# A change to a kernel

A Trainium2 kernel in Tile for eight cores. Each change is traced through the code before it is run; then its result is given, and at the end why.

## The inputs

From the reference program:

~~~python
kernel_name = 'mk_decoder_postln_d1_seqx_r8_ec508d'
~~~

The reference program's inputs, by name, type and shape, before any split over the cores:

~~~text
x: bfloat16 [32, 128, 128]
ctx_1024: bfloat16 [32, 77, 128]
mask_1x1xSxS2_fk1: bfloat16 [1, 1, 128, 77]
L0_attn_w_qkv: bfloat16 [128, 3072]
L0_attn_w_gates: bfloat16 [128, 16]
L0_attn_w_out: bfloat16 [1024, 128]
L0_xattn_wq: bfloat16 [128, 128]
L0_xattn_bq: bfloat16 [128]
L0_xattn_wk: bfloat16 [128, 128]
L0_xattn_bk: bfloat16 [128]
L0_xattn_wv: bfloat16 [128, 128]
L0_xattn_bv: bfloat16 [128]
L0_xattn_wo: bfloat16 [128, 128]
L0_xattn_bo: bfloat16 [128]
L0_ffn_Wr: bfloat16 [128, 8]
L0_ffn_W1: bfloat16 [8, 128, 512]
L0_ffn_b1: bfloat16 [8, 512]
L0_ffn_W2: bfloat16 [8, 512, 128]
L0_ffn_b2: bfloat16 [8, 128]
~~~

## The kernel

This version passes the check below. Lines that stand in the diff are not repeated here, as marked.

~~~python
from concourse import bass, mybir
from concourse.masks import make_identity
F32 = mybir.dt.float32
F16 = mybir.dt.float16
BF16 = mybir.dt.bfloat16
ALU = mybir.AluOpType
ACT = mybir.ActivationFunctionType
AX = mybir.AxisListType
B, S, D, H, DH = 4, 128, 128, 16, 64
SK = 77
E, F = 8, 512
# ... lines 12 to 24 stand in the diff
    k.x = cp.tile([128, B, D], BF16, name="x")
    q1.dma_start(out=k.x[:], in_=ins["x"].rearrange("b s d -> s b d"))
    k.wqkv = cp.tile([128, 3, H * DH], BF16, name="wqkv")
    w = ins["L0_attn_w_qkv"].rearrange("d (t e) -> d t e", t=3)
    q2.dma_start(out=k.wqkv[:, 0:2, 0:512], in_=w[:, 0:2, 0:512])
    q1.dma_start(out=k.wqkv[:, 0:2, 512:1024], in_=w[:, 0:2, 512:1024])
    q2.dma_start(out=k.wqkv[:, 2, :], in_=w[:, 2, :])
    k.wg = cp.tile([128, H], BF16, name="wg")
    q1.dma_start(out=k.wg[:], in_=ins["L0_attn_w_gates"][:, :])
    k.ctx = cp.tile([SK, B, D], BF16, name="ctx")
    q1.dma_start(out=k.ctx[:], in_=ins["ctx_1024"].rearrange("b s d -> s b d"))
    k.wx = {}
    for n in ("wk", "wv", "wq", "wo"):
        k.wx[n] = cp.tile([128, 128], BF16, name="x" + n)
        q1.dma_start(out=k.wx[n][:], in_=ins["L0_xattn_" + n][:, :])
    k.bx = {}
    for n in ("bk", "bq"):
        k.bx[n] = cp.tile([128, 1], BF16, name="x" + n)
        q1.dma_start(out=k.bx[n][:], in_=ins["L0_xattn_" + n].rearrange("(d o) -> d o", o=1))
    for n in ("bv", "bo"):
        k.bx[n] = cp.tile([128, 128], BF16, name="x" + n)
        nc.gpsimd.memset(k.bx[n][:], 0.0)
        q1.dma_start(out=k.bx[n][0:1, :], in_=ins["L0_xattn_" + n].rearrange("(o d) -> o d", o=1))
    k.mask = cp.tile([128, SK], BF16, name="mask")
    q1.dma_start(out=k.mask[:], in_=ins["mask_1x1xSxS2_fk1"][0, 0, :, :])
    k.wo = cp.tile([128, 8, D], BF16, name="wo")
    q1.dma_start(out=k.wo[:], in_=ins["L0_attn_w_out"].rearrange("(c p) f -> p c f", p=128))
    k.wr = cp.tile([128, E], BF16, name="wr")
    q1.dma_start(out=k.wr[:], in_=ins["L0_ffn_Wr"][:, :])
    k.b1 = cp.tile([128, F], BF16, name="b1")
    nc.gpsimd.memset(k.b1[:], 0.0)
    q1.dma_start(out=k.b1[0:E, :], in_=ins["L0_ffn_b1"][:, :])
    k.b2 = cp.tile([128, D], BF16, name="b2")
    nc.gpsimd.memset(k.b2[:], 0.0)
    q1.dma_start(out=k.b2[0:E, :], in_=ins["L0_ffn_b2"][:, :])
    k.w1 = cp.tile([128, E, F], BF16, name="w1")
    for i in range(2):
        q1.dma_start(out=k.w1[:, 4 * i:4 * i + 4], in_=ins["L0_ffn_W1"][4 * i:4 * i + 4].rearrange("e d f -> d e f"))
    k.w2 = cp.tile([128, F // 128, E, D], BF16, name="w2")
    for c in range(4):
        q1.dma_start(out=k.w2[:, c], in_=ins["L0_ffn_W2"][:, 128 * c:128 * c + 128, :].rearrange("e p d -> p e d"))
def constants(k, cp):
    nc = k.nc
    g = nc.gpsimd
    k.warm = cp.tile([128, 512], BF16, name="warm")
    nc.vector.memset(k.warm[:], 0.0)
    k.ident = cp.tile([128, 128], BF16, name="ident")
    make_identity(nc, k.ident[:])
    k.tri = cp.tile([128, 64], BF16, name="tri")
    g.memset(k.tri[:], 1.0)
# ... lines 75 to 85 stand in the diff
    k.vm = cp.tile([SK, B * H, XD + 1], BF16, name="vm")
    nc.vector.memset(k.vm[:, :, XD:XD + 1], 1.0)
    k.ones = cp.tile([128, 128], BF16, name="ones")
# ... lines 89 to 95 stand in the diff
    for e in range(E):
        nc.vector.memset(k.desc[:, e:e + 1], float(E - e))
    k.maskj = cp.tile([128, 4], F32, name="maskj")
    t = cp.tile([128, 4, 4], F32, name="hsel")
    tv = t[:].rearrange("p g j -> p (g j)")
    g.memset(tv, 1.0)
    g.affine_select(out=tv, in_=tv, compare_op=ALU.is_ge, fill=0.0, base=0, pattern=[[-8, 16]], channel_multiplier=1)
    g.affine_select(out=tv, in_=tv, compare_op=ALU.is_ge, fill=0.0, base=7, pattern=[[8, 16]], channel_multiplier=-1)
    g.tensor_tensor(t[:, 0:2, :], t[:, 0:2, :], t[:, 2:4, :], ALU.add)
# ... lines 105 to 386 stand in the diff
        for b in range(B):
            nc.sync.dma_start(out=o[b], in_=every[b][:])
~~~

## The check

Each version is built for the chip and then run in the instruction-level simulator with its race detector on. The run must end, and the outputs must be finite and agree with the reference within bounds. A version can fail by a data race, a semaphore race, a deadlock, NaN or inf, wrong values, a read of memory that it has not written, or a refusal by the build. The simulator fills memory that was never written with NaN and refuses most reads of bytes that still belong to an earlier tile. Tile gives a tile its slot at its first write; tiles of one tag take their slots in the order in which the code first writes them, while other ready work may be reordered; a deadlock over slots is found when the kernel is built. The race detector takes semaphore waits and drains, with what follows from them, as order. Queue order serves between TensorE's matmuls and transposes, except in the row-tile case below; on another engine it does not order a compute instruction's write after an earlier compute instruction's read, whatever the distance. It also counts as data races, when nothing orders them, two engines on one PSUM bank and 32-partition quadrant, reads included; two matmuls from different row tiles of one tiling mode into one bank and quadrant; and two Pool instructions in which different Q7 cores both read or both write the same 16 partitions, the cores being counted from each operand's start partition. A wait on an engine's compute instruction covers its earlier compute instructions. Most reads of SBUF or PSUM bytes last written under another tensor's name are refused, padding included.

## Change 1, to the kernel above

~~~diff
--- before.py
+++ after.py
@@ -12,13 +12,128 @@
 EPS = 1e-5
 SOFTCAP = 50.0
 XD = 8
-START = (2, 5, 9, 13)
-CTX = 6
 def input_shard_spec():
     ax = ("core_a", "core_b", "hbm")
     return {"x": (ax, None, None), "ctx_1024": (ax, None, None)}
 class K:
     pass
+LAT = {"PE": 0.20, "ACT": 0.20, "DVE": 0.20, "POOL": 0.12, "DMA": 0.0}
+SAME = {"PE": 0.0, "ACT": 0.15, "DVE": 0.125, "POOL": 0.1}
+ENGINES = ("PE", "ACT", "DVE", "POOL")
+BIAS = 2.0
+NPAIR, NSINGLE = 3, 2
+TABLE = 1.28
+GELU = ([], [], [], [])
+class Op:
+    pass
+class Plan:
+    def __init__(self):
+        self.ops, self.wr, self.rd, self.tiles = [], {}, {}, []
+    def tile(self, kind, dtype=F32):
+        t = Op()
+        t.kind, t.dtype, t.users, t.slot, t.ap, t.left = kind, dtype, [], None, None, 0
+        self.tiles.append(t)
+        return t
+    def op(self, engs, fn, r=(), w=(), p=(), b=0, table=None, late=()):
+        o = Op()
+        o.late = late
+        o.i, o.engs, o.fn, o.b, o.table, o.p, o.deps, o.succ = len(self.ops), engs, fn, b, table, tuple(p), set(), []
+        for x in r:
+            assert x in self.wr, x
+            o.deps.update(self.wr[x])
+            self.rd.setdefault(x, []).append(o)
+        for x in w:
+            o.deps.update(self.rd.get(x, ()))
+            self.wr.setdefault(x, []).append(o)
+        for t in p:
+            o.deps.update(u for u in t.users if ("PE" in u.engs) != ("PE" in engs))
+            t.users.append(o)
+            t.left += 1
+        self.ops.append(o)
+        return o
+    def have(self, name, at):
+        o = self.op({"DMA": 0.0}, None, w=[name])
+        o.at = at
+    def schedule(self):
+        for o in self.ops:
+            for x in o.late:
+                o.deps.update(self.wr[x])
+            for d in o.deps:
+                d.succ.append(o)
+        order, left = [o for o in self.ops if not o.deps], {o: len(o.deps) for o in self.ops}
+        for o in order:
+            for s in o.succ:
+                left[s] -= 1
+                if not left[s]:
+                    order.append(s)
+        for o in reversed(order):
+            o.bl = min(o.engs.values()) + max([LAT[min(o.engs, key=o.engs.get)] + s.bl for s in o.succ], default=0.0)
+            o.pri = o.bl - BIAS * o.b
+        free = {e: 0.0 for e in ENGINES}
+        slots = {"pair": [0.0] * NPAIR, "single": [0.0] * NSINGLE}
+        loaded, done, ready = "exp", 0, []
+        left = {o: len(o.deps) for o in self.ops}
+        def finish(o):
+            for s in o.succ:
+                left[s] -= 1
+                if not left[s]:
+                    ready.append(s)
+            for t in o.p:
+                t.left -= 1
+                if not t.left:
+                    slots[t.kind][t.slot] = max(u.end + LAT[u.eng] for u in t.users)
+        for o in self.ops:
+            if "DMA" in o.engs:
+                o.start = o.end = o.at
+                o.eng = "DMA"
+                done += 1
+        for o in [o for o in self.ops if "DMA" in o.engs]:
+            finish(o)
+        ready += [o for o in self.ops if not o.deps and "DMA" not in o.engs]
+        while done < len(self.ops):
+            best = None
+            for e in ENGINES:
+                c = []
+                for o in ready:
+                    if e not in o.engs:
+                        continue
+                    est = max([free[e]] + [d.end + (SAME[e] if d.eng == e else LAT[d.eng]) for d in o.deps])
+                    need = [t for t in o.p if t.slot is None]
+                    for kind in ("pair", "single"):
+                        n = sum(t.kind == kind for t in need)
+                        if n:
+                            est = max(est, sorted(slots[kind])[n - 1])
+                    if o.table and o.table != loaded:
+                        est += TABLE
+                    c.append((est, o))
+                if c:
+                    lo = min(x[0] for x in c)
+                    est, o = max((x for x in c if x[0] <= lo + 0.05), key=lambda x: x[1].pri)
+                    if best is None or (est, -o.pri) < (best[0], -best[1].pri):
+                        best = (est, o, e)
+            est, o, e = best
+            assert est < 1e8
+            ready.remove(o)
+            for t in o.p:
+                if t.slot is None:
+                    t.slot = min(range(len(slots[t.kind])), key=lambda s: slots[t.kind][s])
+                    slots[t.kind][t.slot] = 1e9
+            if o.table:
+                loaded = o.table
+            o.start, o.end, o.eng = est, est + o.engs[e], e
+            free[e] = o.end
+            done += 1
+            finish(o)
+        return max(o.end for o in self.ops)
+    def emit(self, pool):
+        for o in sorted((o for o in self.ops if o.fn), key=lambda o: (o.start, o.i)):
+            for t in o.p:
+                if t.ap is None:
+                    if t.kind == "pair":
+                        t.ap = pool.tile([128, 2, 512], F32, name=f"pair{t.slot}")
+                    else:
+                        t.ap = pool.tile([128, 512 if t.dtype == F32 else 1024], t.dtype, name=f"single{t.slot}")
+            o.fn(o.eng)
 def load(k, ins, cp):
     nc = k.nc
     q1, q2, q3 = nc.sync, nc.scalar, nc.gpsimd
@@ -75,11 +190,10 @@
     for i in range(2):
         g.affine_select(out=k.tri[64 * i:64 * i + 64, :], in_=k.tri[64 * i:64 * i + 64, :], compare_op=ALU.is_ge, fill=0.0, base=0,
                         pattern=[[1, 64]], channel_multiplier=-1)
-    k.P = [[[cp.tile([128, 2, 256], BF16, name=f"P{r}{o}{y}") for y in range(2)] for o in range(2)] for r in range(4)]
-    for r in range(4):
+    k.P = [[cp.tile([128, 4, 256], BF16, name=f"P{r}{o}") for o in range(2)] for r in range(B)]
+    for r in range(B):
         for o in range(2):
-            for y in range(2):
-                nc.vector.memset(k.P[r][o][y][:, :, 0:64], 0.0)
+            nc.gpsimd.memset(k.P[r][o][:, :, 0:64], 0.0)
     k.V = [cp.tile([128, 2, 8, 65], BF16, name=f"V{r}") for r in range(4)]
     for r in range(4):
         nc.vector.memset(k.V[r][:, :, :, 64:65], 1.0)
@@ -89,7 +203,7 @@
     nc.vector.memset(k.ones[:], 1.0)
     k.ohT = [cp.tile([128, 128], F16, name=f"ohT{b}") for b in range(B)]
     for b in range(B):
-        g.memset(k.ohT[b][:], 0.0)
+        nc.vector.memset(k.ohT[b][:], 0.0)
     k.mhalf = cp.tile([128, 1], F32, name="mhalf")
     nc.vector.memset(k.mhalf[:], -0.5)
     k.desc = cp.tile([128, E], F32, name="desc")
@@ -105,282 +219,302 @@
     g.tensor_tensor(k.maskj[:], t[:, 0, :], t[:, 1, :], ALU.add)
     k.ident16 = cp.tile([128, 128], F16, name="ident16")
     g.tensor_copy(k.ident16[:], k.ident[:])
-def layernorm(k, wk, src, dst):
+def kernel_plan(k, cp, res, send):
     nc = k.nc
-    st = wk.tile([128, 6], F32, name="ln_st")
-    mv = wk.tile([128, 2], F32, name="ln_mv")
-    y = wk.tile([128, 1], F32, name="ln_y")
-    nc.vector.bn_stats(st[:], src)
-    nc.vector.bn_aggr(mv[:], st[:])
-    nc.vector.tensor_scalar(y[:], mv[:, 1:2], EPS, None, ALU.add)
-    nc.gpsimd.tensor_tensor(y[:], y[:], k.mhalf[:], ALU.pow)
-    nc.vector.tensor_scalar(dst, src, mv[:, 0:1], y[:], ALU.subtract, ALU.mult)
-def copy(k, i, dst, src):
-    if i:
-        k.nc.scalar.activation(dst, src, ACT.Copy)
-    else:
-        k.nc.vector.tensor_copy(dst, src)
-def front(k, cp, mm):
-    nc = k.nc
-    p = mm.tile([128, 512], F32, name="mm")
-    for i in range(6):
-        nc.tensor.matmul(p[:], lhsT=k.warm[:, 0:128], rhs=k.warm[:], start=True, stop=True)
-    tp = mm.tile([128, 1024], BF16, name="mm")
-    for b in range(B):
-        nc.tensor.transpose(tp[:, bass.ts(b, 128)], k.x[:, b, :], k.ident[:])
+    pl = Plan()
+    op, tile = pl.op, pl.tile
+    mmul, vec, pool = nc.tensor.matmul, nc.vector, nc.gpsimd
+    def copy(dst, src, n=512, dt=F32):
+        def fn(e):
+            d, s = dst(), src()
+            if e == "ACT":
+                nc.scalar.activation(d, s, ACT.Copy)
+            else:
+                vec.tensor_copy(d, s)
+        act, dve = 0.06 + n * 0.000833, 0.06 + n * (0.00105 if dt == F32 else 0.00053)
+        return {"ACT": act, "DVE": dve}, fn
+    for name, at in (("x", 2.8), ("qk0", 3.5), ("qk1", 4.3), ("wv", 5.1), ("wg", 5.2), ("ctx", 5.6), ("xwk", 5.8), ("xwv", 6.0), ("xwq", 6.2), ("xwo", 6.4),
+                     ("bk", 7.1), ("bq", 7.5), ("bv", 7.8), ("bo", 8.2), ("mask", 8.8), ("wo", 10.5), ("wr", 10.6), ("b1", 10.7), ("b2", 10.8), ("w1", 13.8), ("w2", 19.8)):
+        pl.have(name, at)
+    def layernorm(b, tag, src, dst, keys, p=()):
+        st = cp.tile([128, 6], F32, name=f"st{tag}{b}")
+        mv = cp.tile([128, 2], F32, name=f"mv{tag}{b}")
+        ve = cp.tile([128, 1], F32, name=f"ve{tag}{b}")
+        y = cp.tile([128, 1], F32, name=f"y{tag}{b}")
+        n = (tag, b)
+        op({"DVE": 0.2}, lambda e: vec.bn_stats(st[:], src()), r=keys, w=[("st",) + n], p=p, b=b)
+        op({"DVE": 0.075}, lambda e: vec.bn_aggr(mv[:], st[:]), r=[("st",) + n], w=[("mv",) + n], b=b)
+        op({"DVE": 0.07}, lambda e: vec.tensor_scalar(ve[:], mv[:, 1:2], EPS, None, ALU.add), r=[("mv",) + n], w=[("ve",) + n], b=b)
+        op({"POOL": 0.51}, lambda e: pool.tensor_tensor(y[:], ve[:], k.mhalf[:], ALU.pow), r=[("ve",) + n], w=[("y",) + n], b=b)
+        op({"DVE": 0.3}, lambda e: vec.tensor_scalar(dst, src(), mv[:, 0:1], y[:], ALU.subtract, ALU.mult), r=[("y",) + n], w=[(tag, b)], p=p, b=b)
+    t0 = tile("single", BF16)
     k.xT = cp.tile([128, B, 128], BF16, name="xT")
-    nc.vector.tensor_copy(k.xT[:].rearrange("p b s -> p (b s)"), tp[:, 0:512])
     xT = k.xT[:].rearrange("p b s -> p (b s)")
-    k.qT, k.kT = [], []
+    def f(e):
+        for b in range(B):
+            nc.tensor.transpose(t0.ap[:, bass.ts(b, 128)], k.x[:, b, :], k.ident[:])
+    op({"PE": 0.43}, f, r=["x"], p=[t0])
+    op(*copy(lambda: xT, lambda: t0.ap[:, 0:512], 512, BF16), w=["xT"], p=[t0])
+    k.qT = [cp.tile([128, B, 128], BF16, name=f"q{c}") for c in range(8)]
+    k.kT = [cp.tile([128, B, 128], BF16, name=f"k{c}") for c in range(8)]
     for c in range(8):
-        for t, lst in ((0, k.qT), (1, k.kT)):
-            p = mm.tile([128, 512], F32, name="mm")
-            nc.tensor.matmul(p[:], lhsT=k.wqkv[:, t, bass.ts(c, 128)], rhs=xT, start=True, stop=True)
-            d = cp.tile([128, B, 128], BF16, name=f"qk{t}{c}")
-            copy(k, t, d[:].rearrange("p b s -> p (b s)"), p[:])
-            lst.append(d)
-        if c % 2:
-            yield
-    p = mm.tile([128, 512], F32, name="mm")
-    for b in range(B):
-        nc.tensor.matmul(p[:, 16 * b:16 * b + 16], lhsT=k.xT[:, b, :], rhs=k.wg[:], start=True, stop=True)
+        t = tile("pair")
+        def f(e, c=c, t=t):
+            for i in range(2):
+                mmul(t.ap[:, i], lhsT=k.wqkv[:, i, bass.ts(c, 128)], rhs=xT, start=True, stop=True)
+        op({"PE": 0.6}, f, r=["xT", "qk%d" % (c // 4)], p=[t], b=c // 4)
+        for i, lst in ((0, k.qT), (1, k.kT)):
+            op(*copy(lambda lst=lst, c=c: lst[c][:].rearrange("p b s -> p (b s)"), lambda t=t, i=i: t.ap[:, i]), w=[("qk", c)], p=[t], b=c // 4)
     k.gt = cp.tile([128, B, H], F32, name="gt")
     gt = k.gt[:].rearrange("p b h -> p (b h)")
-    nc.scalar.activation(gt, p[:, 0:B * H], ACT.Tanh, scale=0.5)
-    nc.gpsimd.tensor_scalar(gt, gt, 1.0, 0.5, ALU.add, ALU.mult)
-def ctx_side(k, cp, mm):
-    nc = k.nc
-    tp = mm.tile([128, 1024], BF16, name="mm")
-    for b in range(B):
-        nc.tensor.transpose(tp[:, b * 80:b * 80 + SK], k.ctx[:, b, :], k.ident[0:SK, 0:SK])
+    tg = tile("single")
+    def f(e):
+        for b in range(B):
+            mmul(tg.ap[:, 16 * b:16 * b + 16], lhsT=k.xT[:, b, :], rhs=k.wg[:], start=True, stop=True)
+    op({"PE": 0.15}, f, r=["xT", "wg"], p=[tg], b=0.5)
+    op({"ACT": 0.12}, lambda e: nc.scalar.activation(gt, tg.ap[:, 0:B * H], ACT.Tanh, scale=0.5), w=["gt0"], p=[tg], b=0.5, table="exp")
+    op({"POOL": 0.2}, lambda e: pool.tensor_scalar(gt, gt, 1.0, 0.5, ALU.add, ALU.mult), r=["gt0"], w=["gt"], b=0.5)
     k.bkf = cp.tile([128, 1], F32, name="bkf")
     k.bqf = cp.tile([128, 1], F32, name="bqf")
-    nc.gpsimd.tensor_copy(k.bkf[:], k.bx["bk"][:])
-    nc.gpsimd.tensor_copy(k.bqf[:], k.bx["bq"][:])
-    nc.tensor.transpose(tp[0:SK, 320:448], k.mask[:], k.ident[:])
+    k.bkm = cp.tile([128, 4], F32, name="bkm")
     k.mb = cp.tile([SK, 1], F32, name="mb")
-    nc.vector.tensor_scalar(k.mb[:], tp[0:SK, 320:321], -1e9, None, ALU.mult)
     cT = cp.tile([128, B, SK], BF16, name="cT")
-    nc.vector.tensor_copy(cT[:], tp[:, 0:320].rearrange("p (b s) -> p b s", b=B)[:, :, 0:SK])
-    p = mm.tile([128, 512], F32, name="mm")
-    nc.tensor.matmul(p[:, 0:B * SK], lhsT=k.wx["wk"][:], rhs=cT[:].rearrange("p b s -> p (b s)"), start=True, stop=True)
-    yield
     k.km = cp.tile([128, 4, B * SK], F16, name="km")
+    op({"POOL": 0.1}, lambda e: pool.tensor_copy(k.bkf[:], k.bx["bk"][:]), r=["bk"], w=["bkf"], b=0.5)
+    op({"POOL": 0.1}, lambda e: pool.tensor_copy(k.bqf[:], k.bx["bq"][:]), r=["bq"], w=["bqf"], b=0.5)
+    op({"POOL": 0.1}, lambda e: pool.tensor_scalar(k.bkm[:], k.maskj[:], k.bkf[:], None, ALU.mult), r=["bkf"], w=["bkm"], b=0.5)
+    tc_ = tile("single", BF16)
+    def f(e):
+        for b in range(B):
+            nc.tensor.transpose(tc_.ap[:, b * 80:b * 80 + SK], k.ctx[:, b, :], k.ident[0:SK, 0:SK])
+    op({"PE": 0.4}, f, r=["ctx"], p=[tc_], b=0.5)
+    op({"DVE": 0.23}, lambda e: vec.tensor_copy(cT[:], tc_.ap[:, 0:320].rearrange("p (b s) -> p b s", b=B)[:, :, 0:SK]), w=["cT"], p=[tc_], b=0.5)
+    tm = tile("single", BF16)
+    op({"PE": 0.15}, lambda e: nc.tensor.transpose(tm.ap[0:SK, 0:128], k.mask[:], k.ident[:]), r=["mask"], p=[tm], b=0.5)
+    op({"DVE": 0.1}, lambda e: vec.tensor_scalar(k.mb[:], tm.ap[0:SK, 0:1], -1e9, None, ALU.mult), w=["mb"], p=[tm], b=0.5)
+    tk = tile("single")
+    op({"PE": 0.2}, lambda e: mmul(tk.ap[:, 0:B * SK], lhsT=k.wx["wk"][:], rhs=cT[:].rearrange("p b s -> p (b s)"), start=True, stop=True), r=["cT", "xwk"], p=[tk], b=0.5)
     for j in range(4):
-        nc.vector.tensor_scalar(k.km[:, j, :], p[:, 0:B * SK], k.bkf[:], k.maskj[:, j:j + 1], ALU.add, ALU.mult)
-    yield
-    p = mm.tile([128, 512], F32, name="mm")
+        def f(e, j=j):
+            if e == "ACT":
+                nc.scalar.activation(k.km[:, j, :], tk.ap[:, 0:B * SK], ACT.Identity, scale=k.maskj[:, j:j + 1], bias=k.bkm[:, j:j + 1])
+            else:
+                vec.tensor_scalar(k.km[:, j, :], tk.ap[:, 0:B * SK], k.bkf[:], k.maskj[:, j:j + 1], ALU.add, ALU.mult)
+        op({"ACT": 0.42, "DVE": 0.51}, f, r=["bkm"], w=["km"], p=[tk], b=0.5)
+    tv = tile("single")
+    def f(e):
+        for b in range(B):
+            mmul(tv.ap[0:SK, bass.ts(b, 128)], lhsT=cT[:, b, :], rhs=k.wx["wv"][:], start=True, stop=False)
+            mmul(tv.ap[0:SK, bass.ts(b, 128)], lhsT=k.ones[:, 0:SK], rhs=k.bx["bv"][:], start=False, stop=True)
+    op({"PE": 0.6}, f, r=["cT", "xwv", "bv"], p=[tv], b=0.5)
+    op(*copy(lambda: k.vm[:, :, 0:XD], lambda: tv.ap[0:SK, :].rearrange("p (u c) -> p u c", c=XD)), w=["vm"], p=[tv], b=0.5)
+    def batch(b):
+        V = k.V[b]
+        wv = k.wqkv[:, 2, :].rearrange("p (g i c) -> p i g c", g=4, i=2)
+        tV = tile("pair")
+        def f(e):
+            for t in range(2):
+                for i in range(2):
+                    mmul(tV.ap[64 * i:64 * i + 64, t].rearrange("p (g c) -> p g c", g=4), lhsT=k.xT[:, b, 64 * t:64 * t + 64], rhs=wv[:, i], start=True, stop=True)
+        op({"PE": 0.6}, f, r=["xT", "wv"], p=[tV], b=b)
+        for t in range(2):
+            op(*copy(lambda t=t: V[:, t, :, 0:64], lambda t=t: tV.ap[:, t].rearrange("p (h d) -> p h d", h=8)), w=[("V", b)], p=[tV], b=b)
+        OT = cp.tile([128, 8, 128], BF16, name=f"OT{b}")
+        for o in range(2):
+            tS = tile("pair")
+            P = k.P[b][o]
+            def f(e, o=o, tS=tS):
+                for g in range(2):
+                    G = 2 * o + g
+                    for hi in range(2):
+                        for y in range(2):
+                            r = slice(64 * y, 64 * y + 64)
+                            base = 192 * g + (0 if hi else 64)
+                            for i in range(2):
+                                c = 2 * G + i
+                                mmul(tS.ap[64 * i:64 * i + 64, y, base:base + (64 if hi else 128)], lhsT=k.kT[c][r, b, 64 * hi:64 * hi + 64],
+                                     rhs=k.qT[c][r, b, 64 * hi:128], start=True, stop=True)
+            op({"PE": 0.5}, f, r=[("qk", 4 * o + c) for c in range(4)], p=[tS], b=b)
+            op({"ACT": 0.69}, lambda e, tS=tS: nc.scalar.activation(tS.ap[:, :, 0:384], tS.ap[:, :, 0:384], ACT.Tanh, scale=DH ** -0.5 / SOFTCAP),
+               w=[("th", b, o)], p=[tS], b=b, table="exp")
+            op({"ACT": 0.72}, lambda e, tS=tS, P=P: nc.scalar.activation(P[:, :, 64:256].rearrange("p (y g) c -> p y g c", y=2), tS.ap[:, :, 0:384].rearrange("p y (g c) -> p y g c", g=2), ACT.Exp, scale=SOFTCAP),
+               r=[("th", b, o)], w=[("P0", b, o)], p=[tS], b=b, table="exp")
+            def f(e, P=P):
+                dg = P[:, :, 64:192].rearrange("p g (f c) -> p g f c", f=2)
+                (vec if e == "DVE" else pool).tensor_tensor(dg, dg, k.tri[:].unsqueeze(1).unsqueeze(1).broadcast_to([128, 4, 2, 64]), ALU.mult)
+            op({"POOL": 1.15, "DVE": 0.36}, f, r=[("P0", b, o)], w=[("P", b, o)], b=b)
+            tO = tile("pair")
+            def f(e, o=o, P=P, tO=tO):
+                for g in range(2):
+                    G = 2 * o + g
+                    for y in range(2):
+                        for hi in range(2):
+                            for i in range(2):
+                                r = slice(64 * i, 64 * i + 64)
+                                u = 65 * (2 * g + y)
+                                mmul(tO.ap[:, i, u:u + 65], lhsT=P[r, 2 * y + g, 128 - 128 * hi:256 - 128 * hi], rhs=V[r, hi, 2 * G + y, :], start=hi == 0, stop=hi == 1)
+            op({"PE": 0.6}, f, r=[("P", b, o), ("V", b)], p=[tO], b=b)
+            rec = k.rec1[:, b, o]
+            rg = cp.tile([128, 2, 4], F32, name=f"rg{b}{o}")
+            On = cp.tile([128, 2, 4, 64], BF16, name=f"On{b}{o}")
+            def Ov(tO=tO):
+                return tO.ap[:, :, 0:260].rearrange("p i (h d) -> p i h d", h=4)
+            op({"DVE": 0.12}, lambda e, rec=rec, Ov=Ov: vec.reciprocal(rec, Ov()[:, :, :, 64]), w=[("rec", b, o)], p=[tO], b=b)
+            op({"DVE": 0.07}, lambda e, rec=rec, rg=rg, o=o: vec.tensor_tensor(
+                rg[:].rearrange("p i (g y) -> p i g y", g=2), k.gt[:, b, 8 * o:8 * o + 8].rearrange("p (g i y) -> p i g y", g=2, i=2),
+                rec.rearrange("p i (g y) -> p i g y", g=2), ALU.mult), r=["gt", ("rec", b, o)], w=[("rg", b, o)], b=b)
+            op({"DVE": 0.61}, lambda e, rg=rg, On=On, Ov=Ov: vec.tensor_tensor(On[:], Ov()[:, :, :, 0:64], rg[:].unsqueeze(3).broadcast_to([128, 2, 4, 64]), ALU.mult),
+               r=[("rg", b, o)], w=[("On", b, o)], p=[tO], b=b)
+            tT = tile("single", BF16)
+            def f(e, On=On, tT=tT):
+                for c in range(4):
+                    nc.tensor.transpose(tT.ap[:, bass.ts(c, 128)], On[:, c // 2, 2 * (c % 2):2 * (c % 2) + 2, :].rearrange("p h d -> p (h d)"), k.ident[:])
+            op({"PE": 0.3}, f, r=[("On", b, o)], p=[tT], b=b)
+            op(*copy(lambda o=o: OT[:, 4 * o:4 * o + 4, :].rearrange("p c q -> p (c q)"), lambda tT=tT: tT.ap[:, 0:512], 512, BF16), w=[("OT", b)], p=[tT], b=b)
+        t1 = tile("single")
+        def f(e):
+            for c in range(8):
+                o, i, g = c // 4, c // 2 % 2, c % 2
+                mmul(t1.ap[:, 0:128], lhsT=OT[:, c, :], rhs=k.wo[:, 2 * (2 * o + g) + i, :], start=c == 0, stop=False)
+            mmul(t1.ap[:, 0:128], lhsT=k.ident[:], rhs=k.x[:, b, :], start=False, stop=True)
+        op({"PE": 0.62}, f, r=[("OT", b), "wo"], p=[t1], b=b)
+        layernorm(b, "x1", lambda: t1.ap[:, 0:128], k.x1[:, b, :], [], [t1])
+        x1T = cp.tile([128, 128], F16, name=f"x1T{b}")
+        xq = cp.tile([128, 128], F16, name=f"xq{b}")
+        ta, tq = tile("single", F16), tile("single")
+        op({"PE": 0.1}, lambda e: nc.tensor.transpose(ta.ap[:, 0:128], k.x1[:, b, :], k.ident16[:]), r=[("x1", b)], p=[ta], b=b)
+        op(*copy(lambda: x1T[:], lambda: ta.ap[:, 0:128], 128, F16), w=[("x1T", b)], p=[ta], b=b)
+        op({"PE": 0.1}, lambda e: mmul(tq.ap[:, 0:128], lhsT=k.wx["wq"][:], rhs=x1T[:], start=True, stop=True), r=[("x1T", b), "xwq"], p=[tq], b=b)
+        def f(e):
+            if e == "ACT":
+                nc.scalar.activation(xq[:], tq.ap[:, 0:128], ACT.Identity, bias=k.bqf[:])
+            else:
+                vec.tensor_scalar(xq[:], tq.ap[:, 0:128], k.bqf[:], None, ALU.add)
+        op({"ACT": 0.26, "DVE": 0.26}, f, r=["bqf"], w=[("xq", b)], p=[tq], b=b)
+        PX = cp.tile([SK, 4, 512], BF16, name=f"PX{b}")
+        ts = [tile("pair") for _ in range(2)]
+        def f(e):
+            for j in range(4):
+                for g in range(4):
+                    r = slice(32 * g, 32 * g + 32)
+                    mmul(ts[g // 2].ap[0:SK, g % 2, bass.ts(j, 128)], lhsT=k.km[r, j, SK * b:SK * b + SK], rhs=xq[r, :], start=True, stop=True, tile_position=(32 * g, 0))
+        op({"PE": 0.55}, f, r=[("xq", b), "km"], p=ts, b=b)
+        for h in range(2):
+            op({"ACT": 1.0}, lambda e, h=h: nc.scalar.activation(PX[:, 2 * h:2 * h + 2, :], ts[h].ap[0:SK], ACT.Exp, scale=XD ** -0.5, bias=k.mb[:]),
+               r=["mb"], w=[("PX", b, h)], p=[ts[h]], b=b, table="exp")
+        tA = tile("single")
+        for h in range(2):
+            def f(e, h=h):
+                for u in range(8 * h, 8 * h + 8):
+                    mmul(tA.ap[:, 9 * u:9 * u + 9], lhsT=PX[:, u // 4, bass.ts(u % 4, 128)], rhs=k.vm[:, H * b + u, :], start=True, stop=True)
+            op({"PE": 0.28}, f, r=[("PX", b, h), "vm"], p=[tA], b=b)
+        xn = cp.tile([128, H, XD], F16, name=f"xn{b}")
+        xo = cp.tile([128, 128], F16, name=f"xo{b}")
+        rec2 = k.rec2[:, b, :]
+        pv = lambda: tA.ap[:, 0:9 * H].rearrange("p (h c) -> p h c", c=9)
+        op({"DVE": 0.165}, lambda e: vec.reciprocal(rec2, pv()[:, :, XD]), w=[("rec2", b)], p=[tA], b=b)
+        op({"DVE": 0.2}, lambda e: vec.tensor_tensor(xn[:], pv()[:, :, 0:XD], rec2.unsqueeze(2).broadcast_to([128, H, XD]), ALU.mult), r=[("rec2", b)], w=[("xn", b)], p=[tA], b=b)
+        tx, tw = tile("single", F16), tile("single")
+        op({"PE": 0.1}, lambda e: nc.tensor.transpose(tx.ap[:, 0:128], xn[:].rearrange("p h c -> p (h c)"), k.ident16[:]), r=[("xn", b)], p=[tx], b=b)
+        op(*copy(lambda: xo[:], lambda: tx.ap[:, 0:128], 128, F16), w=[("xo", b)], p=[tx], b=b)
+        def f(e):
+            mmul(tw.ap[:, 0:128], lhsT=xo[:], rhs=k.wx["wo"][:], start=True, stop=False)
+            mmul(tw.ap[:, 0:128], lhsT=k.ones[:], rhs=k.bx["bo"][:], start=False, stop=False)
+            mmul(tw.ap[:, 0:128], lhsT=k.ident16[:], rhs=k.x1[:, b, :], start=False, stop=True)
+        op({"PE": 0.25}, f, r=[("xo", b), ("x1", b), "xwo", "bo"], p=[tw], b=b)
+        layernorm(b, "x2", lambda: tw.ap[:, 0:128], k.x2[:, b, :], [], [tw])
+        x2T = cp.tile([128, 128], F16, name=f"x2T{b}")
+        nm = cp.tile([128, 2], F32, name=f"nm{b}")
+        w_ = cp.tile([128, E], F32, name=f"w{b}")
+        oh = cp.tile([128, E], F16, name=f"oh{b}")
+        l = cp.tile([128, E], F32, name=f"l{b}")
+        l2 = cp.tile([128, E], F32, name=f"l2{b}")
+        sx = cp.tile([128, 1], F32, name=f"sx{b}")
+        pm = cp.tile([128, 1], F32, name=f"pm{b}")
+        t2, tr = tile("single", F16), tile("single")
+        op({"PE": 0.1}, lambda e: nc.tensor.transpose(t2.ap[:, 0:128], k.x2[:, b, :], k.ident16[:]), r=[("x2", b)], p=[t2], b=b)
+        op(*copy(lambda: x2T[:], lambda: t2.ap[:, 0:128], 128, F16), w=[("x2T", b)], p=[t2], b=b)
+        op({"PE": 0.06}, lambda e: mmul(tr.ap[:, 0:E], lhsT=x2T[:], rhs=k.wr[:], start=True, stop=True), r=[("x2T", b), "wr"], p=[tr], b=b)
+        op({"DVE": 0.075}, lambda e: vec.tensor_reduce(nm[:, 0:1], tr.ap[:, 0:E], AX.X, ALU.max), w=[("nm", b)], p=[tr], b=b)
+        op({"DVE": 0.135}, lambda e: vec.scalar_tensor_tensor(w_[:], tr.ap[:, 0:E], nm[:, 0:1], k.desc[:], ALU.is_equal, ALU.mult), r=[("nm", b)], w=[("w", b)], p=[tr], b=b)
+        op({"DVE": 0.075}, lambda e: vec.tensor_reduce(nm[:, 1:2], w_[:], AX.X, ALU.max), r=[("w", b)], w=[("nm2", b)], b=b)
+        op({"DVE": 0.135}, lambda e: vec.tensor_scalar(oh[:], w_[:], nm[:, 1:2], None, ALU.is_equal), r=[("nm2", b)], w=[("oh", b)], b=b)
+        op({"DVE": 0.135}, lambda e: vec.tensor_scalar(l[:], tr.ap[:, 0:E], nm[:, 0:1], None, ALU.subtract), r=[("nm", b)], w=[("l", b)], p=[tr], b=b)
+        op({"ACT": 0.3}, lambda e: nc.scalar.activation(l2[:], l[:], ACT.Exp, accum_out=sx[:]), r=[("l", b)], w=[("sx", b)], b=b, table="exp")
+        op({"DVE": 0.075}, lambda e: vec.reciprocal(pm[:], sx[:]), r=[("sx", b)], w=[("pm", b)], b=b)
+        ohT = k.ohT[b]
+        th = tile("single", F16)
+        op({"PE": 0.1}, lambda e: nc.tensor.transpose(th.ap[0:E, 0:128], oh[:], k.ident16[:]), r=[("oh", b)], p=[th], b=b)
+        op(*copy(lambda: ohT[0:E, :], lambda: th.ap[0:E, 0:128], 128, F16), w=[("ohT", b)], p=[th], b=b)
+        DG = cp.tile([128, E, 128], F16, name=f"DG{b}")
+        xm = cp.tile([128, E, 128], F16, name=f"xm{b}")
+        y = cp.tile([128, E, 128], BF16, name=f"ye{b}")
+        h = cp.tile([128, 4, 128], BF16, name=f"h{b}")
+        r_ = cp.tile([128, 128], F32, name=f"r{b}")
+        tX = tile("pair")
+        for i in range(2):
+            def f(e, i=i):
+                (vec if e == "DVE" else pool).tensor_tensor(DG[:, 4 * i:4 * i + 4, :], k.ident16[:].unsqueeze(1).broadcast_to([128, 4, 128]),
+                                                            oh[:, 4 * i:4 * i + 4].unsqueeze(2).broadcast_to([128, 4, 128]), ALU.mult)
+            op({"DVE": 0.6, "POOL": 1.0}, f, r=[("oh", b)], w=[("DG", b, i)], b=b)
+            op({"PE": 0.3}, lambda e, i=i: mmul(tX.ap[:, i], lhsT=k.x2[:, b, :], rhs=DG[:, 4 * i:4 * i + 4, :].rearrange("p e t -> p (e t)"), start=True, stop=True),
+               r=[("DG", b, i), ("x2", b)], p=[tX], b=b)
+        for i in range(2):
+            op(*copy(lambda i=i: xm[:, 4 * i:4 * i + 4, :].rearrange("p e t -> p (e t)"), lambda i=i: tX.ap[:, i]), w=[("xm", b)], p=[tX], b=b)
+        tz = tile("single")
+        for c in range(4):
+            def f(e, c=c):
+                for x in range(E):
+                    mmul(tz.ap[:, bass.ts(c, 128)], lhsT=k.w1[:, x, bass.ts(c, 128)], rhs=xm[:, x, :], start=x == 0, stop=False)
+                mmul(tz.ap[:, bass.ts(c, 128)], lhsT=k.b1[:, bass.ts(c, 128)], rhs=ohT[:], start=False, stop=True)
+            op({"PE": 0.62}, f, r=[("xm", b), ("ohT", b), "w1", "b1"], p=[tz], b=b)
+        op({"ACT": 0.48}, lambda e: nc.scalar.activation(h[:].rearrange("p c t -> p (c t)"), tz.ap[:], ACT.Gelu), late=k.gelu_after[b], w=[("h", b)], p=[tz], b=b, table="gelu")
+        tY = tile("pair")
+        for i in range(2):
+            for q in range(2):
+                def f(e, i=i, q=q):
+                    for c in range(2 * q, 2 * q + 2):
+                        mmul(tY.ap[:, i], lhsT=h[:, c, :], rhs=k.w2[:, c, 4 * i:4 * i + 4, :].rearrange("p e d -> p (e d)"), start=c == 0, stop=c == 3)
+                op({"PE": 0.53}, f, r=[("h", b), "w2"], p=[tY], b=b)
+            eng, fn = copy(lambda i=i: y[:, 4 * i:4 * i + 4, :].rearrange("p e d -> p (e d)"), lambda i=i: tY.ap[:, i])
+            op(eng, fn, w=[("ye", b)], p=[tY], b=b)
+        tf = tile("single")
+        def f(e):
+            for x in range(E):
+                mmul(tf.ap[:, 0:128], lhsT=DG[:, x, :], rhs=y[:, x, :], start=x == 0, stop=False)
+            mmul(tf.ap[:, 0:128], lhsT=ohT[:], rhs=k.b2[:], start=False, stop=True)
+        op({"PE": 0.62}, f, r=[("ye", b), ("ohT", b), "b2"], p=[tf], b=b)
+        op({"DVE": 0.27}, lambda e: vec.scalar_tensor_tensor(r_[:], tf.ap[:, 0:128], pm[:], k.x2[:, b, :], ALU.mult, ALU.add), r=[("pm", b)], w=[("r", b)], p=[tf], b=b)
+        layernorm(b, "res", lambda: r_[:], res[b][:], [("r", b)])
+        op({"POOL": 0.1}, lambda e: send(b), r=[("res", b)], b=b)
     for b in range(B):
-        nc.tensor.matmul(p[0:SK, bass.ts(b, 128)], lhsT=cT[:, b, :], rhs=k.wx["wv"][:], start=True, stop=False)
-        nc.tensor.matmul(p[0:SK, bass.ts(b, 128)], lhsT=k.ones[:, 0:SK], rhs=k.bx["bv"][:], start=False, stop=True)
-    nc.vector.tensor_copy(k.vm[:, :, 0:XD], p[0:SK, :].rearrange("p (u c) -> p u c", c=XD))
-def self_attn(k, b, mm):
-    nc = k.nc
-    V = k.V[b]
-    wv = k.wqkv[:, 2, :].rearrange("p (g i c) -> p i g c", g=4, i=2)
-    for t in range(2):
-        p = mm.tile([128, 512], F32, name="mm")
-        for i in range(2):
-            nc.tensor.matmul(p[64 * i:64 * i + 64, :].rearrange("p (g c) -> p g c", g=4), lhsT=k.xT[:, b, 64 * t:64 * t + 64], rhs=wv[:, i], start=True, stop=True)
-        copy(k, 1, V[:, t, :, 0:64], p[:].rearrange("p (h d) -> p h d", h=8))
-    for o in range(2):
-        s = [mm.tile([128, 512], F32, name="mm") for y in range(2)]
-        for g in range(2):
-            G = 2 * o + g
-            for hi in range(2):
-                for y in range(2):
-                    r = slice(64 * y, 64 * y + 64)
-                    base = 192 * g + (0 if hi else 64)
-                    for i in range(2):
-                        c = 2 * G + i
-                        nc.tensor.matmul(s[y][64 * i:64 * i + 64, base:base + (64 if hi else 128)], lhsT=k.kT[c][r, b, 64 * hi:64 * hi + 64],
-                                         rhs=k.qT[c][r, b, 64 * hi:128], start=True, stop=True)
-        yield
-        for y in range(2):
-            nc.scalar.activation(s[y][:, 0:384], s[y][:, 0:384], ACT.Tanh, scale=DH ** -0.5 / SOFTCAP)
-            P = k.P[b][o][y]
-            nc.scalar.activation(P[:, :, 64:256], s[y][:, 0:384].rearrange("p (g c) -> p g c", g=2), ACT.Exp, scale=SOFTCAP)
-            dg = P[:, :, 64:192].rearrange("p g (f c) -> p g f c", f=2)
-            nc.gpsimd.tensor_tensor(dg, dg, k.tri[:].unsqueeze(1).unsqueeze(1).broadcast_to([128, 2, 2, 64]), ALU.mult)
-def self_out(k, b, wk, mm, dp):
-    nc = k.nc
-    V = k.V[b]
-    OT = wk.tile([128, 8, 128], BF16, name="OT")
-    for o in range(2):
-        O = dp.tile([128, 2, 512], F32, name="O")
-        for g in range(2):
-            G = 2 * o + g
-            for y in range(2):
-                P = k.P[b][o][y]
-                for hi in range(2):
-                    for i in range(2):
-                        r = slice(64 * i, 64 * i + 64)
-                        u = 65 * (2 * g + y)
-                        nc.tensor.matmul(O[:, i, u:u + 65], lhsT=P[r, g, 128 - 128 * hi:256 - 128 * hi], rhs=V[r, hi, 2 * G + y, :], start=hi == 0, stop=hi == 1)
-        yield
-        On = wk.tile([128, 2, 4, 64], BF16, name="On")
-        Ov = O[:, :, 0:260].rearrange("p i (h d) -> p i h d", h=4)
-        rec = k.rec1[:, b, o]
-        nc.vector.reciprocal(rec, Ov[:, :, :, 64])
-        rg = wk.tile([128, 2, 4], F32, name="rg")
-        nc.vector.tensor_tensor(rg[:].rearrange("p i (g y) -> p i g y", g=2), k.gt[:, b, 8 * o:8 * o + 8].rearrange("p (g i y) -> p i g y", g=2, i=2),
-                                rec.rearrange("p i (g y) -> p i g y", g=2), ALU.mult)
-        for i in range(2):
-            nc.vector.tensor_tensor(On[:, i], Ov[:, i, :, 0:64], rg[:, i, :].unsqueeze(2).broadcast_to([128, 4, 64]), ALU.mult)
-        yield
-        tp = mm.tile([128, 1024], BF16, name="mm")
-        for c in range(4):
-            nc.tensor.transpose(tp[:, bass.ts(c, 128)], On[:, c // 2, 2 * (c % 2):2 * (c % 2) + 2, :].rearrange("p h d -> p (h d)"), k.ident[:])
-        copy(k, 0, OT[:, 4 * o:4 * o + 4, :].rearrange("p c q -> p (c q)"), tp[:, 0:512])
-    yield
-    p = mm.tile([128, 512], F32, name="mm")
-    for c in range(8):
-        o, i, g = c // 4, c // 2 % 2, c % 2
-        nc.tensor.matmul(p[:, 0:128], lhsT=OT[:, c, :], rhs=k.wo[:, 2 * (2 * o + g) + i, :], start=c == 0, stop=False)
-    nc.tensor.matmul(p[:, 0:128], lhsT=k.ident[:], rhs=k.x[:, b, :], start=False, stop=True)
-    layernorm(k, wk, p[:, 0:128], k.x1[:, b, :])
-    yield
-def cross_attn(k, b, wk, mm):
-    nc = k.nc
-    tp = mm.tile([128, 1024], F16, name="mm")
-    nc.tensor.transpose(tp[:, 0:128], k.x1[:, b, :], k.ident16[:])
-    x1T = wk.tile([128, 128], F16, name="x1T")
-    nc.vector.tensor_copy(x1T[:], tp[:, 0:128])
-    yield
-    p = mm.tile([128, 512], F32, name="mm")
-    nc.tensor.matmul(p[:, 0:128], lhsT=k.wx["wq"][:], rhs=x1T[:], start=True, stop=True)
-    xq = wk.tile([128, 128], F16, name="xq")
-    nc.vector.tensor_scalar(xq[:], p[:, 0:128], k.bqf[:], None, ALU.add)
-    yield
-    PX = wk.tile([SK, 4, 512], BF16, name="PX")
-    s = [mm.tile([128, 512], F32, name="mm") for g in range(4)]
-    for j in range(4):
-        for g in range(4):
-            r = slice(32 * g, 32 * g + 32)
-            nc.tensor.matmul(s[g][0:SK, bass.ts(j, 128)], lhsT=k.km[r, j, SK * b:SK * b + SK], rhs=xq[r, :], start=True, stop=True, tile_position=(32 * g, 0))
-    yield
-    for g in range(4):
-        nc.scalar.activation(PX[:, g, :], s[g][0:SK, :], ACT.Exp, scale=XD ** -0.5, bias=k.mb[:])
-    yield
-    p = mm.tile([128, 512], F32, name="mm")
-    for h in range(H):
-        nc.tensor.matmul(p[:, 9 * h:9 * h + 9], lhsT=PX[:, h // 4, bass.ts(h % 4, 128)], rhs=k.vm[:, H * b + h, :], start=True, stop=True)
-    pv = p[:, 0:9 * H].rearrange("p (h c) -> p h c", c=9)
-    rec = k.rec2[:, b, :]
-    nc.vector.reciprocal(rec, pv[:, :, XD])
-    xn = wk.tile([128, H, XD], F16, name="xn")
-    nc.vector.tensor_tensor(xn[:], pv[:, :, 0:XD], rec.unsqueeze(2).broadcast_to([128, H, XD]), ALU.mult)
-    yield
-    tp = mm.tile([128, 1024], F16, name="mm")
-    nc.tensor.transpose(tp[:, 0:128], xn[:].rearrange("p h c -> p (h c)"), k.ident16[:])
-    xo = wk.tile([128, 128], F16, name="xo")
-    nc.vector.tensor_copy(xo[:], tp[:, 0:128])
-    yield
-    p = mm.tile([128, 512], F32, name="mm")
-    nc.tensor.matmul(p[:, 0:128], lhsT=xo[:], rhs=k.wx["wo"][:], start=True, stop=False)
-    nc.tensor.matmul(p[:, 0:128], lhsT=k.ones[:], rhs=k.bx["bo"][:], start=False, stop=False)
-    nc.tensor.matmul(p[:, 0:128], lhsT=k.ident16[:], rhs=k.x1[:, b, :], start=False, stop=True)
-    layernorm(k, wk, p[:, 0:128], k.x2[:, b, :])
-    yield
-def route(k, b, wk, mm):
-    nc = k.nc
-    tp = mm.tile([128, 1024], F16, name="mm")
-    nc.tensor.transpose(tp[:, 0:128], k.x2[:, b, :], k.ident16[:])
-    x2T = wk.tile([128, 128], F16, name="x2T")
-    nc.vector.tensor_copy(x2T[:], tp[:, 0:128])
-    yield
-    p = mm.tile([128, 512], F32, name="mm")
-    nc.tensor.matmul(p[:, 0:E], lhsT=x2T[:], rhs=k.wr[:], start=True, stop=True)
-    nm = wk.tile([128, 2], F32, name="nm")
-    nc.vector.tensor_reduce(nm[:, 0:1], p[:, 0:E], AX.X, ALU.max)
-    w = wk.tile([128, E], F32, name="w")
-    nc.vector.scalar_tensor_tensor(w[:], p[:, 0:E], nm[:, 0:1], k.desc[:], ALU.is_equal, ALU.mult)
-    nc.vector.tensor_reduce(nm[:, 1:2], w[:], AX.X, ALU.max)
-    oh = wk.tile([128, E], F16, name="oh")
-    nc.vector.tensor_scalar(oh[:], w[:], nm[:, 1:2], None, ALU.is_equal)
-    l = wk.tile([128, E], F32, name="l")
-    nc.vector.tensor_scalar(l[:], p[:, 0:E], nm[:, 0:1], None, ALU.subtract)
-    sx = wk.tile([128, 1], F32, name="sx")
-    nc.scalar.activation(l[:], l[:], ACT.Exp, accum_out=sx[:])
-    pm = wk.tile([128, 1], F32, name="pm", bufs=4)
-    nc.vector.reciprocal(pm[:], sx[:])
-    yield
-    tp = mm.tile([128, 1024], F16, name="mm")
-    nc.tensor.transpose(tp[0:E, 0:128], oh[:], k.ident16[:])
-    ohT = k.ohT[b]
-    nc.vector.tensor_copy(ohT[0:E, :], tp[0:E, 0:128])
-    DG = wk.tile([128, E, 128], F16, name="DG", bufs=4)
-    for i in range(2):
-        (nc.vector if b == B - 1 else nc.gpsimd).tensor_tensor(DG[:, 4 * i:4 * i + 4, :], k.ident16[:].unsqueeze(1).broadcast_to([128, 4, 128]),
-                                oh[:, 4 * i:4 * i + 4].unsqueeze(2).broadcast_to([128, 4, 128]), ALU.mult)
-    yield
-    xm = wk.tile([128, E, 128], F16, name="xm", bufs=4)
-    for i in range(2):
-        p = mm.tile([128, 512], F32, name="mm")
-        nc.tensor.matmul(p[:], lhsT=k.x2[:, b, :], rhs=DG[:, 4 * i:4 * i + 4, :].rearrange("p e t -> p (e t)"), start=True, stop=True)
-        copy(k, 1, xm[:, 4 * i:4 * i + 4, :].rearrange("p e t -> p (e t)"), p[:])
-    yield
-    k.rt[b] = DG, xm, ohT, pm
-def moe(k, b, wk, mm, res):
-    nc = k.nc
-    DG, xm, ohT, pm = k.rt[b]
-    z = mm.tile([128, 512], F32, name="mm")
-    for c in range(4):
-        for e in range(E):
-            nc.tensor.matmul(z[:, bass.ts(c, 128)], lhsT=k.w1[:, e, bass.ts(c, 128)], rhs=xm[:, e, :], start=e == 0, stop=False)
-        nc.tensor.matmul(z[:, bass.ts(c, 128)], lhsT=k.b1[:, bass.ts(c, 128)], rhs=ohT[:], start=False, stop=True)
-    yield
-    h = wk.tile([128, 4, 128], BF16, name="h")
-    nc.scalar.activation(h[:].rearrange("p c t -> p (c t)"), z[:], ACT.Gelu)
-    yield
-    y = wk.tile([128, E, 128], BF16, name="y")
-    for i in range(2):
-        p = mm.tile([128, 512], F32, name="mm")
-        for c in range(4):
-            nc.tensor.matmul(p[:], lhsT=h[:, c, :], rhs=k.w2[:, c, 4 * i:4 * i + 4, :].rearrange("p e d -> p (e d)"), start=c == 0, stop=c == 3)
-        yield
-        copy(k, 1, y[:, 4 * i:4 * i + 4, :].rearrange("p e d -> p (e d)"), p[:])
-    p = mm.tile([128, 512], F32, name="mm")
-    for e in range(E):
-        nc.tensor.matmul(p[:, 0:128], lhsT=DG[:, e, :], rhs=y[:, e, :], start=e == 0, stop=False)
-    nc.tensor.matmul(p[:, 0:128], lhsT=ohT[:], rhs=k.b2[:], start=False, stop=True)
-    yield
-    r = wk.tile([128, 128], F32, name="r")
-    nc.vector.scalar_tensor_tensor(r[:], p[:, 0:128], pm[:], k.x2[:, b, :], ALU.mult, ALU.add)
-    layernorm(k, wk, r[:], res)
+        batch(b)
+    return pl
 def kernel(tc, ins, outs):
     nc = tc.nc
     k = K()
     k.nc = nc
-    k.rt = {}
     out = outs[0]
-    with tc.sbuf_pool(name="const", bufs=1) as cp, tc.sbuf_pool(name="work", bufs=3) as wk, \
-            tc.psum_pool(name="mm", bufs=6) as mm, tc.psum_pool(name="dp", bufs=1) as dp:
+    ET = mybir.EngineType
+    with tc.sbuf_pool(name="const", bufs=1) as cp, tc.psum_pool(name="ps", bufs=1) as ps:
         load(k, ins, cp)
         constants(k, cp)
         k.rec1 = cp.tile([128, B, 2, 2, 4], F32, name="rec1")
         k.rec2 = cp.tile([128, B, H], F32, name="rec2")
         k.x1 = cp.tile([128, B, 128], F16, name="x1")
         k.x2 = cp.tile([128, B, 128], F16, name="x2")
+        k.gelu_after = GELU
         res = [cp.tile([128, 128], BF16, name=f"res{b}") for b in range(B)]
         every = [cp.tile([128, 8, 128], BF16, name=f"every{b}") for b in range(B)]
         with tc.collective(replica_groups=[list(range(8))], shared_outs=[e[:] for e in every], sems=B) as cc:
             sems = list(cc.sems)
             incs = {}
-            def batch(b):
-                yield from self_attn(k, b, mm)
-                yield from self_out(k, b, wk, mm, dp)
-                yield from cross_attn(k, b, wk, mm)
-                yield from route(k, b, wk, mm)
-                yield from moe(k, b, wk, mm, res[b][:])
+            def send(b):
                 incs[b] = cc.remote_dma_broadcast_einops(every[b][:], res[b][:], remote_sem=sems[b], repeat="R p f -> S p R f")
-            gens = [(0, front(k, cp, mm))] + [(START[b], batch(b)) for b in range(B)] + [(CTX, ctx_side(k, cp, mm))]
-            t = 0
-            while gens:
-                for g in list(gens):
-                    if t >= g[0] and next(g[1], g) is g:
-                        gens.remove(g)
-                t += 1
+            pl = kernel_plan(k, cp, res, send)
+            pl.schedule()
+            with tc.manual_schedule(engines={ET.PE, ET.Activation, ET.DVE, ET.Pool}):
+                pl.emit(ps)
             for b in range(B):
                 cc.wait_inc(sems[b], incs[b], acquire=[every[b][:]])
         o = out.rearrange("(r b) s d -> b s r d", r=8)
~~~

### Trace

1. The diff, hunk by hunk.
   - Header: drops `START` and `CTX`; adds `Op`, `Plan`, a list scheduler at trace time, and `emit`, which makes PSUM tiles `pair0..2` (two banks each) and `single0..1` (one bank).
   - `constants`: `k.P` becomes eight `[128, 4, 256]` tiles, zeroed by Pool; `ohT` is zeroed by VectorE.
   - Generators `front` to `moe` become `kernel_plan`. Work tiles move from `wk` (bufs=3) to `cp` (bufs=1), with names such as `f"OT{b}"`, `f"w{b}"`, `f"l{b}"`.
   - `kernel`: pools `const` and `ps`, both bufs=1; `send(b)` replaces the tail of `batch`; emission runs under `tc.manual_schedule`. Semaphores `sems[b]` stay.

2. PSUM space. Three pairs of 4 KiB and two singles of 2 KiB make 6 + 2 = 8 banks. The F32 `512` and 16-bit `1024` singles are both 2 KiB. This fits exactly.

3. Can a slot in `ps` be emitted in the wrong order? A tile's slot is set to 1e9 when taken and to `max(u.end + LAT[u.eng] ...)` when `t.left` reaches 0. The next user has `est` at or above that, and `emit` sorts by `start`. So every user of the old tile is emitted before the first write of the new one. The score op needs two pairs at once and takes `sorted(slots[kind])[1]`, so both are free. Closed.

4. Row tiles and banks. Scores: `tS.ap[64 * i:..., y, ...]` has contraction rows 64y, so row tile y stays in bank y. Output: `tO.ap[:, i, u:u + 65]` has rows 64i and bank i. Cross scores: `ts[g // 2].ap[0:SK, g % 2, ...]` gives g = 0, 1, 2, 3 four different banks. No two row tiles share a bank.

5. Indexing of `P`. For hi=1 the base is 192g, 64 wide, which lands in P columns 64:128; for hi=0 the base is 192g+64, 128 wide, in P columns 128:256. The read is `P[r, 2 * y + g, 128 - 128 * hi:256 - 128 * hi]`, and the exp write splits dim 1 as (y g). The indices agree; columns 0:64 are zeroed. The multiply by `tri` covers 64:192 as two blocks. Values hold.

6. Split accumulation in `tY`. Ops q=0 (c=0, 1, `start` at c=0) and q=1 (c=2, 3) have no dependency on each other. Can q=1 go first? Both have the same deps, the same successors and so the same `est` and `pri`. `succ` is filled in op order, `ready` keeps it, and `max` returns the first maximum, so q=0 is picked. The Trainium skill on PSUM says a matmul without `first_mm` adds where the bit is set; nothing else touches that bank between the two ops. `tz` has four whole groups in disjoint columns, and clearing bits of a finished group loses no data. Closed.

7. `km` on ACT or DVE. ACT computes in·mask + bk·mask, equal to (in + bk)·mask, with `bkm` written before through key `"bkm"`. Two engines may read bank `tk`; same-bank accesses of two engines within one tensor are serialized by Tile.

8. Closures. `h` is a loop variable before it is a tile, but the loops bind `h=h`; `y`, `t1`, `tz`, `tf` are locals of one `batch` call. `late=k.gelu_after[b]` is an empty list, so it adds no edge. All `r` keys are written by an earlier `op` or `have`.

9. Names in `cp`. The pool has bufs=1, and tiles sharing a name share a slot: that is what `pair{t.slot}` relies on here. Are all new names unique?
   - `load` has x, wqkv, wg, ctx, xwk to xbo, mask, wo, wr, b1, b2, `w1`, `w2`.
   - `l0..l3` against `l20..l23`: distinct. `ye0` against `yx10`: distinct. `oh0` against `ohT0`: distinct. `q0..7` and `k0..7` are distinct from the loads.
   - `w_ = cp.tile([128, E], F32, name=f"w{b}")` gives w0, w1, w2, w3. For b=1 this is `"w1"`, and for b=2 `"w2"`, the names of `k.w1 = cp.tile([128, E, F], BF16, name="w1")` and `k.w2`.
   Two names collide.

10. Following tag `w1`. It has one slot, sized to the larger tile, 8·512·2 = 8192 bytes. The first tile first written is `k.w1`, by the two DMAs in `load`, emitted before the plan. The second is `w_` of batch 1, first written by `vec.scalar_tensor_tensor(w_[:], tr.ap[:, 0:E], ...)`. That write needs the slot, so `k.w1` must be released after all its accessors. These include `lhsT=k.w1[:, x, bass.ts(c, 128)]` in `tz` of batches 0, 1, 2 and 3.

11. Does batch 1's `tz` depend on that write? `w_` feeds `nm2`, then `oh`, then `DG`, then the `tX` matmul, then `xm`, and `tz` has `r=[("xm", b), ("ohT", b), "w1", "b1"]`. So batch 1's `tz` comes after the write to `w_`, while the write must wait for the release, which waits for `tz`. That is a cycle. The old `w` sat in `wk`, where no weight has that name.

12. Tag `w2` repeats it: `w_` of batch 2 needs the release of `k.w2`, which `tY` of batch 2 reads after its own `oh`, `xm` and `h`. Batches 0 and 3 use fresh names. The plan's own scheduler models only PSUM slots and does not see this.

13. Rest. `cp` comes to roughly 150 KiB per partition, well below the limit. `send(b)` follows `("res", b)` and uses one semaphore per batch, with `cc.wait_inc` after emission.

14. Weighing. PSUM slots, banks, indices and accumulation order all close. The collision of `f"w{b}"` with the expert weights is certain on every schedule, because the data chain itself closes the cycle. The slot wait can never be met, and such a deadlock is found at build time, before any value is computed. The forecast is a deadlock.

Verdict before the run: it deadlocks (chance of passing: 5 in 100).

### Result

The version deadlocked.

~~~text
concourse.bass_interp.DeadlockException: Deadlock detected!
Tile w1_309 (needed by I-1176, InstTensorScalarPtr from kernel.py::439) is waiting for a slot of tag 'w1' (without tag= or offset=, a tile's tag is its name) of pool 'const' (bufs=1); all of that tag's slots are held by w1_140.
Tile single0_1184 (needed by I-1185, InstMatmult from kernel.py::421) is waiting for a slot of tag 'single0' (without tag= or offset=, a tile's tag is its name) of pool 'ps' (bufs=1); all of that tag's slots are held by single0_1171.
If the tiles on a line above must be live at the same time, raise bufs= for their tag or give some of them another tag.
Core 0, ins I-1178, InstTensorScalarPtr from kernel.py::442 deadlocked waiting for instruction I-1176, InstTensorScalarPtr from kernel.py::439 to start in instruction I-1178
Core 0, ins I-1179, InstTensorReduce from kernel.py::440 deadlocked waiting for instruction I-1176, InstTensorScalarPtr from kernel.py::439 to complete in instruction I-1179
Core 0, ins I-1179, InstTensorReduce from kernel.py::440 deadlocked waiting for instruction I-1178, InstTensorScalarPtr from kernel.py::442 to start in instruction I-1179
Core 0, ins I-1182, InstTensorScalarPtr from kernel.py::441 deadlocked waiting for instruction I-1176, InstTensorScalarPtr from kernel.py::439 to complete in instruction I-1182
Core 0, ins I-1182, InstTensorScalarPtr from kernel.py::441 deadlocked waiting for instruction I-1179, InstTensorReduce from kernel.py::440 to complete in instruction I-1182
Core 0, ins I-1183, InstActivation from kernel.py::443 deadlocked waiting for instruction I-1178, InstTensorScalarPtr from kernel.py::442 to complete in instruction I-1183
Core 0, ins I-1186, InstMatmult from kernel.py::422 deadlocked waiting for instruction I-1185, InstMatmult from kernel.py::421 to start in instruction I-1186
Core 0, ins I-1187, InstMatmult from kernel.py::423 deadlocked waiting for instruction I-1186, InstMatmult from kernel.py::422 to start in instruction I-1187
[cut]
~~~

## Trying a fix

Steps 9 to 12 already found this fault. The message's `w1_309`, needed by I-1176 at line 439, is batch 1's `w_`; the holder `w1_140` is `k.w1`. The `single0_1184` line is likely queued behind it. A distinct prefix also frees tag `w2`.

~~~diff
--- before.py
+++ after.py
@@ -426,5 +426,5 @@
         x2T = cp.tile([128, 128], F16, name=f"x2T{b}")
         nm = cp.tile([128, 2], F32, name=f"nm{b}")
-        w_ = cp.tile([128, E], F32, name=f"w{b}")
+        w_ = cp.tile([128, E], F32, name=f"wsel{b}")
         oh = cp.tile([128, E], F16, name=f"oh{b}")
         l = cp.tile([128, E], F32, name=f"l{b}")
~~~

The names `wsel0` to `wsel3` match no other printed tile name, so both expert weights keep their slots and `w_` of batches 1 and 2 gets its own. The cost is two more small slots of 32 bytes of data each before padding, little beside the room left in step 13. The deadlock stopped the build before any value or race was examined, so a fault in the new emission order or in the sends could still show. The printed dependencies appear complete. Chance of passing: 80 in 100.

The patched version passed the check.

The run confirms that one new name clears both the reported deadlock and any on tag `w2`; the patched version was not run on a chip. The patch cures the fault. It keeps the whole change and costs only the two small slots that the forecast counts. No run tested tag `w2` alone, so a deadlock there rests on the trace. Renaming `k.w1` and `k.w2` in `load` would mend it too.

## Why change 1 failed

The rule comes from the message: without `tag=` or `offset=`, "a tile's tag is its name", and pool `const` has `bufs=1`. A tile that shares a name must therefore wait for the release of the one before it.

In the first passing kernel the tile that is now `w_` was `name="w"` in pool `wk`, apart from the weights in `const`, so no wait for a weight's slot could arise.

On a chip. The build stops while the instructions are being ordered, so no program exists and nothing reaches a chip.

The trace in hindsight. Step 9 decided it by listing the names in `cp` and finding `f"w{b}"` against `"w1"` and `"w2"`. Steps 10 and 11 then followed the data chain back to the held slot, and the result bears them out.

Step 12's deadlock on `w2` does not appear in the printed message; in the patched version the same rename removes the shared name. The pass also shows that the doubts of steps 3 to 7 raise no failure in the check.

To carry over. When tiles are added to a one-buffer pool without `tag=` or `offset=`, expand each formatted name and compare it with every other name in that pool, literal or formatted. For a match, ask whether any use of the older tile depends on, or is otherwise ordered after, the newer tile's first write.
